# Layer 1 result stores issued in chunk pairs: four-slot S1 ring at a new arena offset, two store semaphores, and store counts unified in stored_before

A Trainium2 kernel in raw Bass, reviewed for correctness before it was run.

## The reference

~~~python
import numpy as np
import jax
import jax.numpy as jnp
def _softmax(x, axis=-1):
    return jax.nn.softmax(x, axis=axis)
def _gelu(x):
    return jax.nn.gelu(x, approximate=True)
def _silu(x):
    return jax.nn.silu(x)
def _sigmoid(x):
    return jax.nn.sigmoid(x)
def _layernorm(x, axis=-1, eps=1e-05):
    m = jnp.mean(x, axis=axis, keepdims=True)
    v = jnp.var(x, axis=axis, keepdims=True)
    return (x - m) / jnp.sqrt(v + eps)
def _scatter_add(tgt, idx, src, axis=0):
    return tgt.at[idx].add(src)
def _segment_sum(src, seg, n):
    return jax.ops.segment_sum(src, seg, n)
kernel_name = 'mk_gnn_resnorm_d4_gnn_r16_d47cf1'
def setup_inputs(seed: int=0):
    np.random.seed(seed)
    _w = jnp.asarray
    def _rec_inputs():
        import jax
        import jax.numpy as jnp
        _gk = jax.random.key(seed)
        x = -0.000202 + 1 * jax.random.normal(jax.random.fold_in(_gk, 1), (6250, 64), jnp.float32)
        _s = jax.random.randint(jax.random.fold_in(_gk, 2), (50000,), 0, 6250, jnp.int32)
        _d = jax.random.randint(jax.random.fold_in(_gk, 3), (50000,), 0, 6250, jnp.int32)
        _loop = jnp.arange(6250, dtype=jnp.int32)
        src = jnp.concatenate([_s, _d, _loop])
        dst = jnp.concatenate([_d, _s, _loop])
        _o = jnp.argsort(dst, stable=True)
        src = src[_o]
        dst = dst[_o]
        edge_type_16 = jax.random.randint(jax.random.fold_in(_gk, 13), (106250,), 0, 16, jnp.int32)
        edge_type_8 = jax.random.randint(jax.random.fold_in(_gk, 14), (106250,), 0, 8, jnp.int32)
        return (x, src, dst, edge_type_16, edge_type_8)
    x, src, dst, edge_type_16, edge_type_8 = _rec_inputs()
    def _L0_gnn_setup():
        import jax, jax.numpy as jnp
        import numpy as np
        N_NODES = 6250
        N_EDGES = 62500
        D_IN = 64
        D_OUT = 64
        N_RELS = 16
        key = jax.random.key(seed)
        k1, k2, k3, k4, k5 = jax.random.split(key, 5)
        feat = jax.random.normal(k1, (N_NODES, D_IN), dtype=jnp.float32)
        weight = jax.random.normal(k2, (N_RELS, D_IN, D_OUT), dtype=jnp.float32) * 0.05
        src = jax.random.randint(k3, (N_EDGES,), 0, N_NODES)
        dst = jax.random.randint(k4, (N_EDGES,), 0, N_NODES)
        etypes = jax.random.randint(k5, (N_EDGES,), 0, N_RELS)
        return {'feat': feat, 'weight': weight, 'src': src, 'dst': dst, 'etypes': etypes}
    _L0_gnn_all = _L0_gnn_setup()
    _L0_gnn_in = {k: v for k, v in _L0_gnn_all.items() if k in ('weight',)}
    del _L0_gnn_all
    def _L1_gnn_setup():
        import jax, jax.numpy as jnp
        import numpy as np
        N_NODES = 3125
        N_EDGES = 50000
        FEAT_DIM = 64
        key = jax.random.key(seed)
        k1, k2, k3 = jax.random.split(key, 3)
        x = jax.random.normal(k1, (N_NODES, FEAT_DIM), dtype=jnp.float32)
        beta = jnp.ones((1,), dtype=jnp.float32)
        row_index = jnp.sort(jax.random.randint(k2, (N_EDGES,), 0, N_NODES, dtype=jnp.int32))
        col_index = jax.random.randint(k3, (N_EDGES,), 0, N_NODES, dtype=jnp.int32)
        return {'x': x, 'beta': beta, 'row_index': row_index, 'col_index': col_index}
    _L1_gnn_all = _L1_gnn_setup()
    _L1_gnn_in = {k: v for k, v in _L1_gnn_all.items() if k in ('beta',)}
    del _L1_gnn_all
    def _L2_gnn_setup():
        import jax, jax.numpy as jnp
        import numpy as np
        N = 3125
        E = 50000
        H = 6
        F_IN = 64
        F_OUT = 64
        NEG_SLOPE = 0.2
        key = jax.random.key(seed)
        k1, k2, k3, k4, k5 = jax.random.split(key, 5)
        x = jax.random.normal(k1, (N, F_IN), jnp.float32)
        edge_idx = jax.random.randint(k2, (2, E), 0, N, dtype=jnp.int64)
        scale = 1.0 / np.sqrt(F_IN)
        W_l = jax.random.normal(k3, (F_IN, H * F_OUT), jnp.float32) * scale
        W_r = jax.random.normal(k4, (F_IN, H * F_OUT), jnp.float32) * scale
        att = jax.random.normal(k5, (H, F_OUT), jnp.float32) * scale
        bias = jnp.zeros((F_OUT,), jnp.float32)
        return {'x': x, 'edge_idx': edge_idx, 'W_l': W_l, 'W_r': W_r, 'att': att, 'bias': bias}
    _L2_gnn_all = _L2_gnn_setup()
    _L2_gnn_in = {k: v for k, v in _L2_gnn_all.items() if k in ('W_l', 'W_r', 'att', 'bias')}
    del _L2_gnn_all
    def _L3_gnn_setup():
        import jax, jax.numpy as jnp
        import numpy as np
        N_NODES = 6250
        N_EDGES = 100000
        IN_FEAT = 64
        OUT_FEAT = 64
        NUM_RELS = 8
        NUM_BASES = 2
        key = jax.random.key(seed)
        k_feat, k_w, k_c, k_lw, k_src, k_dst, k_et = jax.random.split(key, 7)
        feat = jax.random.normal(k_feat, (N_NODES, IN_FEAT), dtype=jnp.float32)
        bound = 1.0 / np.sqrt(IN_FEAT)
        W = jax.random.uniform(k_w, (NUM_BASES, IN_FEAT, OUT_FEAT), dtype=jnp.float32, minval=-bound, maxval=bound)
        coeff = jax.random.normal(k_c, (NUM_RELS, NUM_BASES), dtype=jnp.float32)
        h_bias = jnp.zeros((OUT_FEAT,), dtype=jnp.float32)
        loop_weight = jax.random.normal(k_lw, (IN_FEAT, OUT_FEAT), dtype=jnp.float32) * (1.0 / np.sqrt(IN_FEAT))
        src = jax.random.randint(k_src, (N_EDGES,), 0, N_NODES, dtype=jnp.int32)
        dst = jax.random.randint(k_dst, (N_EDGES,), 0, N_NODES, dtype=jnp.int32)
        etypes = jax.random.randint(k_et, (N_EDGES,), 0, NUM_RELS, dtype=jnp.int32)
        return {'feat': feat, 'W': W, 'coeff': coeff, 'h_bias': h_bias, 'loop_weight': loop_weight, 'src': src, 'dst': dst, 'etypes': etypes}
    _L3_gnn_all = _L3_gnn_setup()
    _L3_gnn_in = {k: v for k, v in _L3_gnn_all.items() if k in ('W', 'coeff', 'h_bias', 'loop_weight')}
    del _L3_gnn_all
    return {'x': x, 'src': src, 'dst': dst, 'edge_type_16': edge_type_16, 'edge_type_8': edge_type_8, 'L0_gnn_weight': _L0_gnn_in['weight'], 'L1_gnn_beta': _L1_gnn_in['beta'], 'L2_gnn_W_l': _L2_gnn_in['W_l'], 'L2_gnn_W_r': _L2_gnn_in['W_r'], 'L2_gnn_att': _L2_gnn_in['att'], 'L2_gnn_bias': _L2_gnn_in['bias'], 'L3_gnn_W': _L3_gnn_in['W'], 'L3_gnn_coeff': _L3_gnn_in['coeff'], 'L3_gnn_h_bias': _L3_gnn_in['h_bias'], 'L3_gnn_loop_weight': _L3_gnn_in['loop_weight']}
def reference(x, src, dst, edge_type_16, edge_type_8, L0_gnn_weight, L1_gnn_beta, L2_gnn_W_l, L2_gnn_W_r, L2_gnn_att, L2_gnn_bias, L3_gnn_W, L3_gnn_coeff, L3_gnn_h_bias, L3_gnn_loop_weight):
    import jax
    import jax.numpy as jnp
    def _L0_gnn_ref(feat, weight, src, dst, etypes):
        import jax, jax.numpy as jnp
        import numpy as np
        N_NODES = 6250
        N_EDGES = 62500
        D_IN = 64
        D_OUT = 64
        N_RELS = 16
        h = feat[src]
        n_rels = weight.shape[0]
        e, d_out = (h.shape[0], weight.shape[2])
        def step(m, rw):
            r, w_r = rw
            mask = jnp.where(etypes == r, 1.0, 0.0).astype(h.dtype)
            m = m + mask[:, None] * (h @ w_r)
            return (m, None)
        m0 = jnp.zeros((e, d_out), dtype=h.dtype)
        m, _ = jax.lax.scan(step, m0, (jnp.arange(n_rels), weight))
        out = jax.ops.segment_sum(m, dst, num_segments=feat.shape[0])
        return out
    def _L1_gnn_ref(x, beta, row_index, col_index):
        import jax, jax.numpy as jnp
        import numpy as np
        N_NODES = 3125
        N_EDGES = 50000
        FEAT_DIM = 64
        N = x.shape[0]
        eps = 1e-08
        xn = x * jax.lax.rsqrt(jnp.sum(x * x, axis=-1, keepdims=True) + eps)
        att = beta[0] * jnp.sum(xn[row_index] * xn[col_index], axis=-1)
        m = jax.ops.segment_max(att, row_index, num_segments=N)
        m = jnp.where(jnp.isfinite(m), m, 0.0)
        e = jnp.exp(att - m[row_index])
        denom = jax.ops.segment_sum(e, row_index, num_segments=N)
        alpha = e / jnp.maximum(denom[row_index], 1e-16)
        out = jax.ops.segment_sum(alpha[:, None] * x[col_index], row_index, num_segments=N)
        return out
    def _L2_gnn_ref(x, edge_idx, W_l, W_r, att, bias):
        import jax, jax.numpy as jnp
        import numpy as np
        N = 3125
        E = 50000
        H = 6
        F_IN = 64
        F_OUT = 64
        NEG_SLOPE = 0.2
        n = x.shape[0]
        loops = jnp.arange(n, dtype=edge_idx.dtype)
        src = jnp.concatenate([edge_idx[0], loops])
        dst = jnp.concatenate([edge_idx[1], loops])
        gl = (x @ W_l).reshape(n, H, F_OUT)
        gr = (x @ W_r).reshape(n, H, F_OUT)
        s = jax.nn.leaky_relu(gl[src] + gr[dst], NEG_SLOPE)
        e = jnp.einsum('ehf,hf->eh', s, att)
        m = jax.ops.segment_max(e, dst, num_segments=n)
        p = jnp.exp(e - m[dst])
        denom = jax.ops.segment_sum(p, dst, num_segments=n)
        alpha = p / (denom[dst] + 1e-16)
        msg = alpha[:, :, None] * gl[src]
        out = jax.ops.segment_sum(msg, dst, num_segments=n)
        out = out.mean(axis=1) + bias
        return jax.nn.selu(out)
    def _L3_gnn_ref(feat, W, coeff, h_bias, loop_weight, src, dst, etypes):
        import jax, jax.numpy as jnp
        import numpy as np
        N_NODES = 6250
        N_EDGES = 100000
        IN_FEAT = 64
        OUT_FEAT = 64
        NUM_RELS = 8
        NUM_BASES = 2
        n_nodes, in_feat = feat.shape
        num_bases = coeff.shape[1]
        out_feat = W.shape[-1]
        msg = coeff[etypes][:, :, None] * feat[src][:, None, :]
        agg = jax.ops.segment_sum(msg, dst, num_segments=n_nodes)
        h = agg.reshape(n_nodes, num_bases * in_feat) @ W.reshape(num_bases * in_feat, out_feat)
        h = h + h_bias
        h = h + feat @ loop_weight
        return h
    edge_index = jnp.stack([src, dst])
    x = _layernorm(x + _L0_gnn_ref(x, L0_gnn_weight, src, dst, edge_type_16), axis=-1)
    x = _layernorm(x + _L1_gnn_ref(x, L1_gnn_beta, src, dst), axis=-1)
    x = _layernorm(x + _L2_gnn_ref(x, edge_index, L2_gnn_W_l, L2_gnn_W_r, L2_gnn_att, L2_gnn_bias), axis=-1)
    x = _layernorm(x + _L3_gnn_ref(x, L3_gnn_W, L3_gnn_coeff, L3_gnn_h_bias, L3_gnn_loop_weight, src, dst, edge_type_8), axis=-1)
    return x
_drawn_inputs = setup_inputs
def setup_inputs(seed=0):
    import zlib
    import numpy as np
    out = dict(_drawn_inputs(seed))
    spreads = {'L2_gnn_bias': (0.0, 0.1), 'L3_gnn_h_bias': (0.0, 0.295)}
    factors = {}
    for name, (base, spread) in spreads.items():
        noise = np.random.default_rng([zlib.crc32(name.encode()), seed]).standard_normal(out[name].shape)
        drawn = base * np.exp(spread * noise) if base else spread * noise
        out[name] = jnp.asarray(drawn.astype(out[name].dtype))
    for name, factor in factors.items():
        out[name] = (out[name] * factor).astype(out[name].dtype)
    return out
~~~

## The kernel before

This version passed the check below.

Parts that the change does not touch are left out, as marked.

~~~python
import math
from contextlib import ExitStack
import concourse.bass as bass
from concourse import mybir
P = 128
D = 64
N = 6250
NL = 49
NN = P * NL
E = 106250
NC = 832
EP = P * NC
CH = 16
NCH = NC // CH
R0 = 16
R3 = 8
NBS = 2
H = 6
HW = H * 65
RW = HW + H
R1 = 65 + D
BIG = 1e30
SKIP = 200000.0
GN = 7
NG = NL // GN
NB = (NN + 511) // 512
HV = 4
NX = 6
N1 = 5
NGR = CH // 4
FR = 5
N0 = 8
RA = 4
LAM, ALP = 1.0507009873554805, 1.6732632423543772
HF = ((1999, 8), (1361, 9), (1733, 7), (1117, 10), (1871, 6), (1553, 9))
TWINS = [(a_, b_) for a_ in range(len(HF)) for b_ in range(a_)]
NPR = len(TWINS)
class Chain:
    def __init__(self, e, sem):
        self.e, self.sem, self.n = e, sem, 0
    def up(self, ins):
        ins.then_inc(self.sem, 1)
        self.n += 1
    def hold(self):
        if self.n:
            self.e.wait_ge(self.sem, self.n)
    def then(self, make):
        self.hold()
        self.up(make())
def gathered_before(L, b):
    late = sum(16 * CH // 2 for n in (N0, N1)[0:L] if b == (NCH - 1) % n)
    return sum(16 * CH // h * len(range(b // h, NCH, n)) for n, h in ((N0, 1), (N1, 1), (NX, 2), (4, 1))[0:L] if b // h < n) - late
def stored_before(L, b):
    late = sum(m for l, (m, n) in enumerate(((16, N0), (16, 3), (48, 2))[0:L]) if b == (NCH - 1) % n)
    return sum(16 * len(range(b, NCH, n)) for n in (N0, 3, 2, 3)[0:L] if b < n) + late
def bc(a, shape):
    return a.broadcast_to(shape)
def pairs_of(l0, n):
    return [(l0 + i, min(2, n - i), i // 2) for i in range(0, n, 2)]
def build(nc, x, src, dst, et16, et8, w0, beta, wl, wr, att, bias2, w3, coeff, hbias, loopw, out):
    F32 = mybir.dt.float32
    I32 = mybir.dt.int32
    BF16 = mybir.dt.bfloat16
    ALU = mybir.AluOpType
    ACT = mybir.ActivationFunctionType
    AX = mybir.AxisListType.X
    def dram(name, shape, dt=F32):
        return nc.dram_tensor(name, shape, dt).ap()
    y0 = dram("y0", (NN * R0, D))
    xt3 = dram("xt3", (NN, D))
    s0 = dram("s0", (EP + 1, D))
    s1 = dram("s1", (EP + 1, 66))
    s2 = dram("s2", (EP + 1, RW))
    s3 = dram("s3", (EP + 1, NBS * D))
# ... lines 75 to 79 left out
    with ExitStack() as ctx:
# ... lines 81 to 87 left out
        names += [f"{n}{k}" for k in range(2) for n in ("hoh", "hpe", "cnt", "rv", "rp")]
        names += ["el", "ep", "ec", "tl", "late", "lin0", "rz", "rt", "ra", "ry", "rb", "rc"]
        names += ["gx", "cx", "st", "sc", "co", "cf"]
        names += [f"g_{i}" for i in range(2 * NX)] + [f"s_{i}" for i in range(N0)]
        names += [f"ys{i}" for i in range(4)] + [f"nod_{i}" for i in range(2)]
        S = {n: ctx.enter_context(nc.semaphore("k_" + n)) for n in names}
        def sb(name, shape, dt=F32):
            return ctx.enter_context(nc.sbuf_tensor(name, shape, dt))
# ... lines 96 to 101 left out
        X = sb("X", [P, NL, D])
        R = sb("R", [P, NL, D])
# ... lines 104 to 108 left out
        KH = sb("KH", [P, P])
        LOH = sb("LOH", [P, NL])
# ... lines 111 to 123 left out
        WB = sb("WB", [P, D])
        LW = sb("LW", [P, 2, D])
        WLR = sb("WLR", [P, H * D])
        WS = sb("WS", [D, H * D])
# ... lines 128 to 131 left out
        att3 = sb("att3", [P, 3])
        co = sb("co", [P, R3 * 2])
        b2 = sb("b2", [P, D])
        b3 = sb("b3", [P, D])
# ... lines 136 to 141 left out
        ARENA = 38400
        AR = sb("AR", [P, ARENA])
# ... lines 144 to 154 left out
        PS = [ctx.enter_context(nc.psum_tensor(f"ps{i}", [P, 512], F32)) for i in range(8)]
# ... lines 156 to 163 left out
        def chunk_view(st, c):
            return st[0:EP, :].rearrange("(p j) d -> p j d", j=NC)[:, c * CH:(c + 1) * CH, :].rearrange("p j d -> p (j d)")
        def columns_view(st, at, n):
            return st[0:EP, :].rearrange("(p j) d -> p j d", j=NC)[:, at:at + n, :].rearrange("p j d -> p (j d)")
        def columns_of(tab, sl, lo, hi):
# ... lines 169 to 171 left out
        AF = AR[:, 0:NC * 2].bitcast(I32)
# ... lines 173 to 193 left out
        HS = arena(20000, len(HF), NC).bitcast(I32)
        HD = arena(20000 + len(HF) * NC, len(HF), NC).bitcast(I32)
# ... lines 196 to 199 left out
        IO = arena(5000, NN).bitcast(I32)
        CN = arena(5000 + NN, NN)
        JJ = arena(5000 + 2 * NN, NN)
        RR = arena(5000 + 3 * NN, NC, 4).bitcast(I32)
# ... lines 204 to 207 left out
        def resort_v(e, c, k, swap):
            cols = (Dd[:], Si[:], e16t, e8t) if swap else (Si[:], Dd[:], e16t, e8t)
            for i, col in enumerate(cols):
                c.then(lambda: v.tensor_copy(RR[:, :, i], col))
            c.then(lambda: v.tensor_copy(Df, RR[:, :, 1]))
# ... lines 213 to 401 left out
        NBUF = 4
        GB = arena(13200, NBUF, CH * D)
        def lin_at(c, j):
            return 16 * c + j
        def ring0(c):
            b = c % N0
            return arena(33000 + b * CH * D if b < FR else 13200 + (b - FR) * CH * D, CH, D)
        UN0 = [(c, 0, CH) for c in range(FR, NCH - 1)] + [(NCH - 1, 0, CH // 2), (NCH - 1, CH // 2, CH // 2)]
        TT0 = arena(9100, 2, CH * D)
        def raised(sem, L):
            n = {"gx": len(UN0), "cx": len(UN0), "st": len(UN0), "co": len(UN0), "sc": scans_upto(UN0, D, len(UN0))}[sem]
            return n + ({"gx": NCH, "cx": NCH, "st": NCH - 1, "co": NCH + 1, "sc": NCH}[sem] if L > 1 else 0)
        def t0v(i):
            n = UN0[i][2]
# ... lines 416 to 418 left out
        def scans_upto(units, width, i):
            return sum(n * width // 512 for c, j0, n in units[0:i])
        def gates_a(bank, at, n):
            return s.copy(bank[:].rearrange("p (d j) -> p d j", j=n)[:, :, 1:n],
# ... lines 423 to 429 left out
        def turned0_a(e, i):
            c, j0, n = UN0[i]
            e.wait_ge(S["late" if j0 else f"g_{c % N0}"], 16 * n if j0 else 16 * CH * (c // N0) + 16 * n)
            if i >= 2:
                e.wait_ge(S["st"], i)
            s.copy(t0v(i), ring0(c)[:, j0:j0 + n, :].rearrange("p j d -> p d j")).then_inc(S["cx"], 1)
        def summed0_a(e, i):
            c, j0, n = UN0[i]
            e.wait_ge(S["sc"], scans_upto(UN0, D, i + 1))
            s.copy(ring0(c)[:, j0:j0 + n, :], t0v(i).rearrange("p d j -> p j d")).then_inc(S["co"], 1)
        def carry0_v(e, i):
            c, j0, n = UN0[i]
# ... lines 442 to 457 left out
        def linear_chunk_g(e, tab, idx, c):
            b = c % N0
            buf = ring0(c)
            if c >= N0:
                e.wait_ge(S[f"s_{b}"], 16 * (c // N0))
                if c - N0 + 1 < FR:
                    e.wait_ge(S["lin0"], lin_at(c - N0 + 1, 0))
                elif c - N0 + 1 == FR:
                    e.wait_ge(S["st"], 1)
            for j in range(CH):
# ... lines 468 to 473 left out
                gather(buf[:, j, :], tab, idx[:, c * CH + j:c * CH + j + 1],
                       "late" if c == NCH - 1 and j >= CH // 2 else f"g_{b}")
        def linear_chunk_v(e, c):
            buf, prev = ring0(c), ring0(c - 1)
# ... lines 478 to 486 left out
        def linear_chunk_y(e, st, c):
            if c < FR:
                e.wait_ge(S["lin0"], lin_at(c, CH - 1))
                load(e, columns_view(st, c * CH, CH), ring0(c).rearrange("p j d -> p (j d)"), f"s_{c % N0}")
            for i, (cu, j0, n) in enumerate(UN0):
                if cu == c:
                    e.wait_ge(S["co"], i + 1)
                    load(e, columns_view(st, c * CH + j0, n), ring0(c)[:, j0:j0 + n, :].rearrange("p j d -> p (j d)"),
                         f"s_{c % N0}")
        Tl0 = t0v(len(UN0) - 1)[:, :, CH // 2 - 1]
        Z0 = arena(20000, 2, CH * RA * D)
        zT0 = arena(28192, 2, 1024)
        WAB = arena(30300, 2, RA * D)
# ... lines 500 to 503 left out
        YB = ((4, 5), (6, 1))
# ... lines 505 to 558 left out
                yield (ring0(c)[:, at:at + 2, :], PS[YB[u % 2][h]][:].rearrange("p (j b d) -> p j b d", j=2, b=RA)[:, :, b, :],
                       bc(mb0[:, c * CH + at:c * CH + at + 2, b].unsqueeze(2), [P, 2, D]))
        def raw_first_a(e, u):
            e.wait_ge(S["ry"], u + 1)
            for o, y, m_ in raw_out(u, 0):
                s.copy(o, y).then_inc(S["rb"], 1)
        def raw_pick_v(e, u):
            e.wait_ge(S["ry"], u + 1)
            e.wait_ge(S["rb"], 2 * (u + 1))
            for b in range(1, RA):
                for h, (o, y, m_) in enumerate(raw_out(u, b)):
                    if b > 1:
                        e.wait_ge(S["rc"], 6 * u + 2 * (b - 2) + h + 1)
                    v.copy_predicated(o, m_, y).then_inc(S["rc"], 1)
        def stored_all(e, L, n):
            more = (16, 16, 48, 16)[L]
            for b in range(n):
                e.wait_ge(S[f"s_{b}"], stored_before(L, b) + 16 * len(range(b, NCH, n)) + (more if b == (NCH - 1) % n else 0))
        def node_gathers(L, q, NBt, st):
            nb = NBt[:, q % 2, :].rearrange("p (l d) -> p l d", l=GN)
            for i in range(GN):
                gather(nb[:, i, :], st[:], endi[:, q * GN + i:q * GN + i + 1], f"nod_{q % 2}")
        def norm_v(e, c, y, o, stat, n=GN):
            sh = [P, n, D]
            mu, rs, sq = mus[:, 0:n], rss[:, 0:n], sqs[:, 0:n, :]
            c.then(lambda: v.reduce_sum(mu, y, AX))
            c.then(lambda: v.tensor_scalar(mu, mu, 1.0 / D, None, op0=ALU.mult))
            c.then(lambda: v.tensor_tensor(y, y, bc(mu.unsqueeze(2), sh), ALU.subtract))
            c.then(lambda: v.tensor_tensor(sq, y, y, ALU.mult))
            c.then(lambda: v.reduce_sum(rs, sq, AX))
            c.then(lambda: v.tensor_scalar(rs, rs, 1.0 / D, 1e-5, op0=ALU.mult, op1=ALU.add))
            e.wait_ge(*stat)
            c.then(lambda: v.reciprocal(rs, rs))
# ... lines 592 to 656 left out
            e.wait_ge(S["pmd"], 2 + q)
            c.then(lambda: v.tensor_tensor(nb, nb, PS[q][:, 0:GN * D].rearrange("p (l d) -> p l d", l=GN), ALU.add))
            c.then(lambda: v.tensor_tensor(nb, nb, X[:, sl, :], ALU.add))
            norm_v(e, c, nb, X[:, sl, :], (S["na"], 2 * q + 1))
            c.then(lambda: v.tensor_tensor(sq, X[:, sl, :], X[:, sl, :], ALU.mult))
            c.then(lambda: v.reduce_sum(rs, sq, AX))
            c.then(lambda: v.tensor_scalar(rs, rs, 1e-8, None, op0=ALU.add))
            e.wait_ge(S["na"], 2 * q + 2)
            c.then(lambda: v.reciprocal(rs, rs))
            c.then(lambda: v.tensor_copy(xts[:, sl, 0:D], X[:, sl, :]))
            c.then(lambda: v.tensor_copy(xts[:, sl, D], rs))
            c.then(lambda: v.tensor_scalar(mu, rs, bet[:], None, op0=ALU.mult))
            c.then(lambda: v.tensor_tensor(zz[:, sl, :], X[:, sl, :], bc(mu.unsqueeze(2), [P, GN, D]), ALU.mult))
        G1 = arena(0, N1, CH * R1)
        TM1 = arena(35200, CH, D)
        S1 = arena(10500, 3, CH * 66)
        e1, m1 = arena(13700, CH), arena(13720, CH)
        mf1 = arena(13740, CH)
        pf1 = arena(13760, 2, CH + 1)
        pw1 = PS[4][:, 0:2 * (CH + 1)].rearrange("p (k j) -> p k j", k=2)
        xi1 = arena(13800, R1)
        TX1 = arena(31000, 2, CH * D)
        SUM1 = arena(33100, 2, CH * 65)
        def g1v(c):
            return G1[:, c % N1, :].rearrange("p (j d) -> p j d", j=CH)
        def gx1(c):
            return PS[5 + c % 3]
        def sum1(c):
            return SUM1[:, c % 2, :].rearrange("p (d j) -> p d j", j=CH)
        def tx1(c):
            return TX1[:, c % 2, :].rearrange("p (d j) -> p d j", j=CH)
        def q1_at(c):
            return 5 * c + 3 if c else 0
        def f1_at(c, i):
            if c < 3:
                return 4 * c + i + 1
            return 12 + (c - 3) + (i + 1 if c == NCH - 1 else i == 3)
        def xf1(c, k):
            return PS[2 * (c % 2) + k][:].rearrange("p (d j) -> p d j", j=CH)
        def gates1_a(e, c):
            if c >= 3:
                e.wait_ge(S["sc"], raised("sc", 1) + c - 2)
            else:
                e.wait_ge(S["init"], 16)
            gates_a(gx1(c), c * CH, CH).then_inc(S["gx"], 1)
        def summed1_a(e, c):
            e.wait_ge(S["sc"], raised("sc", 1) + c + 1)
            if c >= 3:
                e.wait_ge(S[f"s_{c % 3}"], stored_before(1, c % 3) + 16 * (c // 3))
            n = CH // 2 if c == NCH - 1 else CH
            Sv = S1[:, c % 3, :].rearrange("p (j d) -> p j d", j=CH)
            for j in range(0, CH, n):
                s.copy(Sv[:, j:j + n, 0:65], sum1(c)[:, :, j:j + n].rearrange("p d j -> p j d")).then_inc(S["co"], 1)
        def g1_chunk(e, c, general):
            if c >= N1:
                e.wait_ge(S["p1"], c - N1 + 1)
            if general:
                for j in range(CH):
                    gather(g1v(c)[:, j, :], xt1, Si[:, c * CH + j:c * CH + j + 1], "to")
                e.wait_ge(S["to"], 16 * CH * (c + 1))
            for j in range(CH):
                sem = "late" if c == NCH - 1 and j >= CH // 2 else f"g_{c % N1}"
                if general:
                    gather(g1v(c)[:, j, 65:R1], xd, Dd[:, c * CH + j:c * CH + j + 1], sem)
                else:
                    gather(g1v(c)[:, j, :], xt1, Si[:, c * CH + j:c * CH + j + 1], sem)
        def fill1(e, c, i):
            if i == 0:
                e.wait_ge(S[f"g_{c % N1}"], gathered_before(1, c % N1) + 16 * CH * (c // N1 + 1) - (16 * CH // 2 if c == NCH - 1 else 0))
                if c == NCH - 1:
                    e.wait_ge(S["late"], 16 * CH)
                e.wait_ge(S["gx"], raised("gx", 1) + c + 1)
                m = v.scalar_tensor_tensor(out=tx1(c), in0=bc(gx1(c)[:, 0:CH].unsqueeze(1), [P, D, CH]), scalar=0.5,
                                           in1=g1v(c)[:, :, 65:R1].rearrange("p j d -> p d j"),
                                           op0=ALU.is_lt, op1=ALU.mult)
            elif i == 1 and c == 0:
                e.wait_ge(S["xdi"], 16)
                m = v.tensor_copy(tx1(0)[:, :, 0], xi1[:, 65:R1])
            elif i == 1:
                for k in range(2):
                    m = v.copy_predicated(tx1(c)[:, 32 * k:32 * k + 32, 0], bc(gi[:, c * CH:c * CH + 1], [P, 32]),
                                          xf1(c - 1, k)[:, :, CH - 1])
            else:
                m = v.tensor_tensor_scan(PS[2 * (c % 2) + i - 2][:], gx1(c)[:], TX1[:, c % 2, (i - 2) * 512:(i - 1) * 512], 0.0,
                                         ALU.mult, ALU.add)
            if c < 3 or c == NCH - 1 or i == 3:
                m.then_inc(S["f1"], 1)
        def soft1(e, c, i):
            Gv = g1v(c)
            Sv = S1[:, c % 3, :].rearrange("p (j d) -> p j d", j=CH)
            Sp = S1[:, (c - 1) % 3, :].rearrange("p (j d) -> p j d", j=CH)
            pe_ = pf1[:, c % 2, :]
            if i == 7 and c == 0:
                return
            if i <= 1:
                m = v.tensor_tensor(TM1[:, :, 32 * i:32 * i + 32], Gv[:, :, 32 * i:32 * i + 32],
                                    xf1(c, i).rearrange("p d j -> p j d"), ALU.mult)
            elif i == 2:
                m = v.reduce_sum(e1, TM1, AX)
            elif i == 3:
                m = v.tensor_tensor(e1, e1, Gv[:, :, D], ALU.mult)
            elif i == 4:
                m = v.tensor_tensor_scan(mf1, Bn[:, c * CH:(c + 1) * CH], e1, Sp[:, CH - 1, 65:66] if c else -BIG,
                                         ALU.add, ALU.max)
            elif i == 5:
                m = v.tensor_tensor_scan(m1[:, ::-1], Bn[:, c * CH + 1:(c + 1) * CH + 1][:, ::-1], mf1[:, ::-1],
                                         -BIG, ALU.add, ALU.max)
            elif i == 6:
                m = v.tensor_tensor(pe_[:, 0:CH], e1, m1, ALU.subtract)
            elif i == 7:
                m = v.scalar_tensor_tensor(out=pe_[:, CH:CH + 1], in0=Sp[:, CH - 1, 65:66], scalar=Bn[:, c * CH:c * CH + 1],
                                           in1=m1[:, 0:1], op0=ALU.add, op1=ALU.subtract)
            else:
                if c >= 3:
                    e.wait_ge(S[f"s_{c % 3}"], stored_before(1, c % 3) + 16 * (c // 3))
                m = v.tensor_copy(Sv[:, :, 65], m1)
            if c in (0, NCH - 1) or i in (2, 3, 4, 5, 7):
                m.then_inc(S["q1"], 1)
        def soft1_done(c, i):
            return q1_at(c) + (i + 1 if c in (0, NCH - 1) else (2, 3, 4, 5, 7).index(i) + 1)
        def exp1_a(e, c):
            n_ = CH + 1 if c else CH
            e.wait_ge(S["q1"], soft1_done(c, 7 if c else 6))
            s.activation(pw1[:, c % 2, 0:n_], pf1[:, c % 2, 0:n_], ACT.Exp)
            s.activation(pf1[:, c % 2, 0:n_], pf1[:, c % 2, 0:n_], ACT.Exp).then_inc(S["x1"], 1)
        def px1(e, c):
            Gv = g1v(c)
            pe_ = pw1[:, c % 2, 0:CH]
            e.wait_ge(S["x1"], c + 1)
            v.tensor_tensor(sum1(c)[:, 0:D, :].rearrange("p d j -> p j d"), Gv[:, :, 0:D],
# ... lines 787 to 799 left out
        KE = arena(15400, P)
        LOE = arena(15600, NL)
# ... lines 802 to 853 left out
        def step1_all(e, c):
            e.wait_ge(S["p1"], c + 1)
            step1(e, c, 0)
            if c:
                e.wait_ge(S["st"], raised("st", 1) + c)
            for i in range(1, 4):
                step1(e, c, i)
        def layer1_v(e):
# ... lines 862 to 867 left out
            for c in range(NCH - 2):
# ... lines 869 to 878 left out
                if c:
                    e.wait_ge(S["st"], raised("st", 1) + c)
                elif far:
                    e.wait_ge(S["f1"], f1_at(c + 2, 0))
# ... lines 883 to 897 left out
                e.wait_ge(S["q1"], soft1_done(c + 1, 5))
                for i in (6, 7, 8):
                    soft1(e, c + 1, i)
            px1(e, NCH - 2)
            step1_all(e, NCH - 2)
            fill1_all(e, NCH - 1)
            soft1_all(e, NCH - 1)
            px1(e, NCH - 1)
            step1_all(e, NCH - 1)
        def layer1_g(e, general):
            e.wait_ge(S["xt"], 32 * NG)
            gather(xi1, xt1, Dd[:, 0:1], "xdi")
            for c in range(NCH):
                g1_chunk(e, c, general)
        def layer1_y(e):
            for c in range(NCH):
                n = CH // 2 if c == NCH - 1 else CH
                for j in range(0, CH, n):
                    e.wait_ge(S["co"], raised("co", 1) + c + 1 + j // n)
                    load(e, columns_view(s1, c * CH + j, n), S1[:, c % 3, j * 66:(j + n) * 66], f"s_{c % 3}")
        def mend_tiles(heads, base):
            aw = heads * 65
            o, tiles = base, []
            for shape in ((aw + heads,), (heads, P), (heads, P), (aw,), (heads,), (heads,), (heads,), (heads,), (heads,)):
                tiles.append(arena(o, *shape))
                n = 1
                for k in shape:
                    n *= k
                o += n
            return tiles
        def mend_max_v(e, c, L, Tl, heads, base, i):
            aw = heads * 65
            fr, dgm, mk, Ts, mseg, mc, Mx, w1, w2 = mend_tiles(heads, base)
            ml = Tl[:, aw:aw + heads]
            nb = (heads + 2) // 3
# ... lines 933 to 948 left out
        def mend_soft_v(e, c, L, Tl, heads, base):
            aw = heads * 65
            fr, dgm, mk, Ts, mseg, mc, Mx, w1, w2 = mend_tiles(heads, base)
            e.wait_ge(*((S["co"], raised("co", 2)) if L == 1 else (S["t2"], NC - 1)))
            e.wait_ge(S["ma"], 3 * L - 2)
            Tv = Tl[:, 0:aw].rearrange("p (h d) -> p h d", h=heads)
# ... lines 955 to 985 left out
        def mend_soft_a(e, L, heads, base):
            fr, dgm, mk, Ts, mseg, mc, Mx, w1, w2 = mend_tiles(heads, base)
            e.wait_ge(S["mv"], (L - 1) * 5 + heads + 1)
            s.activation(mseg, mseg, ACT.Exp).then_inc(S["ma"], 1)
            e.wait_ge(S["mv"], (L - 1) * 5 + heads + 4)
            s.activation(w1, w1, ACT.Exp).then_inc(S["ma"], 1)
            s.activation(w2, w2, ACT.Exp).then_inc(S["ma"], 1)
        def mend_row_g(e, L, st, heads, base, nbuf):
            stored_all(e, L, nbuf)
            gather(mend_tiles(heads, base)[0], st[:], fixg[:], "rowg")
        NG1 = arena(23400, 2, GN * 66)
        den = arena(24400, GN)
        xq = arena(24420, 2, 512)
        rl = arena(25500, 2, 3 * 512)
        eto = arena(28600, 2, 512)
        WP = arena(30000, 2, 3 * P)
        VP = arena(30800, 2, 32)
        K1 = 13
        T1 = S1[:, (NCH - 1) % 3, :].rearrange("p (j d) -> p j d", j=CH)[:, CH - 1, :]
        def nodes1_v(e, q):
            nb = NG1[:, q % 2, :].rearrange("p (l d) -> p l d", l=GN)
            sl = slice(q * GN, (q + 1) * GN)
            c = n1c
            e.wait_ge(S[f"nod_{q % 2}"], 1 * 16 * GN * len(range(q % 2, NG, 2)) + 16 * GN * (q // 2 + 1))
            e.wait_ge(S["ec"], q + 1)
            c.then(lambda: v.copy_predicated(nb[:, :, 0:65], bc(has1[:, sl].unsqueeze(2), [P, GN, 65]),
                                             CP1[:, q, :].rearrange("p (l d) -> p l d", l=GN)))
            c.then(lambda: v.tensor_scalar(den, nb[:, :, D], 1e-16, None, op0=ALU.max))
            c.then(lambda: v.reciprocal(den, den))
            c.then(lambda: v.tensor_tensor(nb[:, :, 0:D], nb[:, :, 0:D], bc(den.unsqueeze(2), [P, GN, D]), ALU.mult))
            c.then(lambda: v.tensor_tensor(nb[:, :, 0:D], nb[:, :, 0:D], X[:, sl, :], ALU.add))
            norm_v(e, c, nb[:, :, 0:D], X[:, sl, :], (S["na"], 2 * NG + q + 1))
        def own_t_t(e, q):
            e.wait_ge(S["n1"], K1 * (q + 1))
# ... lines 1020 to 1079 left out
        XS = arena(0, NX, CH * P)
# ... lines 1081 to 1217 left out
        A_ORDER = (0, 1, 2, 3, 4, 5, 6, 7, 16, 17, 8, 9, 10, 11, 12, 13, 14, 15)
        def soft2(e, c, i):
            Sp = s2v(c - 1)
            pq = pf2[:, c % 2, H * CH:H * CH + H]
            if c == 0 and i in (1, 5):
# ... lines 1223 to 1232 left out
            elif i == 1:
                m = v.scalar_tensor_tensor(out=eb[:, :, 0], in0=Sp[:, CH - 1, HW:], scalar=Bn[:, c * CH:c * CH + 1],
                                           in1=eb[:, :, 0], op0=ALU.add, op1=ALU.max)
            elif i == 2:
# ... lines 1237 to 1244 left out
            else:
                m = v.scalar_tensor_tensor(out=pq, in0=Sp[:, CH - 1, HW:], scalar=Bn[:, c * CH:c * CH + 1],
                                           in1=mb2[:, :, 0], op0=ALU.add, op1=ALU.subtract)
            m.then_inc(S["q2"], 1)
        def exp2_a(e, c):
# ... lines 1250 to 1255 left out
            if c >= 2:
                e.wait_ge(S[f"s_{c % 2}"], stored_before(2, c % 2) + 16 * (c // 2))
            if c >= 2:
                e.wait_ge(S["p2"], c)
# ... lines 1260 to 1266 left out
        def px2(e, c, k):
# ... lines 1268 to 1270 left out
            if k == 0:
                e.wait_ge(S["ax"], c + 1)
                if c >= 2:
                    e.wait_ge(S[f"s_{c % 2}"], stored_before(2, c % 2) + 16 * (c // 2))
            m = v.tensor_tensor(s2v(c)[:, cols, 0:n * 65].rearrange("p j (h d) -> p j h d", h=n)[:, :, :, 0:D],
                            bc(xsv(c)[:, cols, 0:D].unsqueeze(2), [P, 2, n, D]),
# ... lines 1277 to 1279 left out
        def px2_a(e, c, i):
            Sv, pe_ = s2v(c), p2v(c)
            if i == 0:
                if c >= 2:
                    e.wait_ge(S[f"s_{c % 2}"], stored_before(2, c % 2) + 16 * (c // 2))
                    e.wait_ge(S["p2"], c)
                e.wait_ge(S["ax"], c + 1)
                s.copy(Sv[:, :, 0:HW].rearrange("p j (h d) -> p j h d", h=H)[:, :, :, D].rearrange("p j h -> p h j"),
                       pe_)
                return
            j, h = divmod(i - 1, H - HV)
            h += HV
            m = s.activation(Sv[:, j, h * 65:h * 65 + D], xsv(c)[:, j, 0:D], ACT.Copy, scale=pe_[:, h, j:j + 1])
            if j % 2 and h == H - 1:
                m.then_inc(S["ap"], 1)
        def step2(e, c, j):
            if c == 0 and j == 0:
                return
            Sv = s2v(c)
            if j == 0 or (c == 0 and j == 1):
                e.wait_ge(S["p2"], c + 1)
# ... lines 1301 to 1304 left out
            if j == 0:
                m = v.tensor_tensor(Sv[:, 0, 0:HW], Sv[:, 0, 0:HW], tmp2.rearrange("p h d -> p (h d)"), ALU.add)
            else:
                m = v.scalar_tensor_tensor(out=Sv[:, j, 0:HW], in0=Sv[:, j - 1, 0:HW],
# ... lines 1309 to 1385 left out
        U = arena(20200, 2, GN * H * D)
        TU = arena(28400, GN, H * D)
# ... lines 1388 to 1390 left out
        RO = arena(36000, GN, D)
        KW, KF, HT = 10, 9, 3
# ... lines 1393 to 1447 left out
        UB = [(b0, min(4, 3 * GN - b0)) for b0 in range(0, 3 * GN, 4)]
# ... lines 1449 to 1520 left out
        CW3 = PS[0][:, 192:192 + 2 * NBS * CH].rearrange("p (k b j) -> p k b j", k=2, b=NBS)
        cov = co[:].rearrange("p (r b) -> p b r", b=NBS)
        Tl3 = SUM3[:, (len(UN3) - 1) % 2, 0:CH // 2 * W3].rearrange("p (x j) -> p x j", j=CH // 2)[:, :, CH // 2 - 1]
        xtl = arena(8000, 2, 512)
# ... lines 1525 to 1532 left out
        def gates3_a(e, i):
            c, j0, n = UN3[i]
            e.wait_ge(S["init"], 20 if n == CH else 21)
            if n == CH and i >= 2:
                e.wait_ge(S["sc"], raised("sc", 3) + scans_upto(UN3, W3, i - 1))
            gates_a(gx3(i), c * CH + j0, n).then_inc(S["gx"], 1)
        def summed3_a(e, i):
            c, j0, n = UN3[i]
            e.wait_ge(S["sc"], raised("sc", 3) + scans_upto(UN3, W3, i + 1))
            if c >= 3:
                e.wait_ge(S[f"s_{c % 3}"], stored_before(3, c % 3) + 16 * (c // 3))
            s.copy(s3v(c)[:, j0:j0 + n, :], sum3(i).rearrange("p x j -> p j x")).then_inc(S["co"], 1)
        def weight3_v(e, i, k):
            c, j0, n = UN3[i]
# ... lines 1547 to 1559 left out
        def basis_chunk_g(e, c):
# ... lines 1561 to 1564 left out
            for j in range(CH):
                gather(buf[:, j, :], xt3, Si[:, c * CH + j:c * CH + j + 1],
                       "late" if c == NCH - 1 and j >= CH // 2 else f"g_{b}")
        def basis_v(e, i):
            c, j0, n = UN3[i]
            b = c % NBUF
            at = c * CH + j0
            rows = GB[:, b, :].rearrange("p (j d) -> p j d", j=CH)[:, j0:j0 + n, :]
            more = i + 1 < len(UN3)
            if j0:
                e.wait_ge(S["late"], 16 * CH + 16 * n)
            else:
                e.wait_ge(S[f"g_{b}"], gathered_before(3, b) + 16 * CH * (c // NBUF) + 16 * n)
            e.wait_ge(S["cf"], 2 + 3 * (i + 1))
            if i >= 2:
                e.wait_ge(S["co"], raised("co", 3) + i - 1)
            v.tensor_tensor(sum3(i).rearrange("p (b d) j -> p j b d", b=NBS), bc(rows.unsqueeze(2), [P, n, NBS, D]),
                            bc(CW3[:, i % 2, :, 0:n].rearrange("p b j -> p j b").unsqueeze(3), [P, n, NBS, D]),
                            ALU.mult).then_inc(S["m3"], 1)
            if more:
                weight3_v(e, i + 1, 0)
            e.wait_ge(S["m3"], i + 1)
            if i:
                e.wait_ge(S["sc"], raised("sc", 3) + scans_upto(UN3, W3, i))
                v.scalar_tensor_tensor(out=sum3(i)[:, :, 0], in0=sum3(i - 1)[:, :, UN3[i - 1][2] - 1],
                                       scalar=gf[:, at:at + 1], in1=sum3(i)[:, :, 0],
                                       op0=ALU.mult, op1=ALU.add).then_inc(S["st"], 1)
            if more:
                weight3_v(e, i + 1, 1)
            if i:
                e.wait_ge(S["st"], raised("st", 3) + i)
            e.wait_ge(S["gx"], raised("gx", 3) + i + 1)
            for k in range(n * W3 // 512):
                part = SUM3[:, i % 2, k * 512:(k + 1) * 512]
                v.tensor_tensor_scan(part, gx3(i)[:], part, 0.0, ALU.mult, ALU.add).then_inc(S["sc"], 1)
                if more and k == 0:
                    weight3_v(e, i + 1, 2)
        def basis_chunk_y(e, i):
            c, j0, n = UN3[i]
            e.wait_ge(S["co"], raised("co", 3) + i + 1)
            load(e, columns_view(s3, c * CH + j0, n), s3v(c)[:, j0:j0 + n, :].rearrange("p j d -> p (j d)"), f"s_{c % 3}")
        def turn3_t(e, q):
            if q:
# ... lines 1608 to 1642 left out
        def pieces_before(q):
            return sum((n + 3) // 4 for l0, n in G3[0:q])
        def ends3(q):
            return 3 * 16 * GN * len(range(q % 2, NG, 2)) + 16 * sum(n for l0, n in G3[q % 2:q + 1:2])
        def ends3_g(q):
            l0, n = G3[q]
            for i in range(n):
                gather(NG3[:, q % 2, i * P:(i + 1) * P], s3[:], endi[:, l0 + i:l0 + i + 1], f"nod_{q % 2}")
        def last3_t(e):
            e.wait_ge(S["sc"], raised("sc", 3) + scans_upto(UN3, W3, len(UN3)))
            t.transpose(PS[2][:, 0:P], Tl3, ident[:]).then_inc(S["pmd"], 1)
            e.wait_ge(S["ata"], 1)
# ... lines 1655 to 1697 left out
        def _(e):
# ... lines 1699 to 1718 left out
            load(e, att3[:], attf.rearrange("(c q) -> q c", c=3), "wts")
            load(e, co[:], coeff.rearrange("r b -> (r b)").partition_broadcast(P), "wts")
            load(e, WB[:], w3.rearrange("b i o -> (b i) o"), "wts")
            e.wait_ge(S["init"], 9)
# ... lines 1723 to 1730 left out
            load(e, s3[EP:EP + 1, :], zrow[0:1, 0:NBS * D], "zrow")
            load(e, s1[EP:EP + 1, :], zr1[:], "zrow")
            load(e, s2[EP:EP + 1, :], zrow[:], "zrow")
            e.wait_ge(S["init"], 4)
# ... lines 1735 to 1769 left out
            for i in range(len(UN3)):
                basis_chunk_y(e, i)
            for q, (l0, n) in enumerate(G3):
                sl = slice(l0, l0 + n)
                e.wait_ge(S["n3"], K3 * (q + 1))
                load(e, rows_view(out, sl), X[:, sl, :].rearrange("p l d -> p (l d)"), "outd")
            e.wait_ge(S["outd"], 16 * len(G3))
        def first_nodes_g(e):
            e.wait_ge(S["zrow"], 64)
            e.wait_ge(S["rv0"], 5)
            stored_all(e, 0, N0)
            node_gathers(0, 0, NG0, s0)
            for q in range(1, NG):
                if q >= 2:
                    e.wait_ge(S["n0"], K0 * (q - 2) + 10)
                node_gathers(0, q, NG0, s0)
        def second_nodes_g(e):
            mend_row_g(e, 1, s1, 1, 14000, 3)
            node_gathers(1, 0, NG1, s1)
            for q in range(1, NG):
                if q >= 2:
                    e.wait_ge(S["n1"], K1 * (q - 1))
                node_gathers(1, q, NG1, s1)
        @block.gpsimd
        def _(e):
            e.wait_ge(S["init"], 1)
            g.affine_select(out=ident[:], in_=ones[:], compare_op=ALU.is_equal, fill=0.0, base=0, pattern=[[-1, P]],
                            channel_multiplier=1).then_inc(S["pl"], 1)
            g.affine_select(out=lower[:], in_=ones[:], compare_op=ALU.is_gt, fill=0.0, base=0, pattern=[[1, P]],
                            channel_multiplier=-1).then_inc(S["pl"], 1)
            g.iota(hi98, [[1, 98]], base=0, channel_multiplier=0).then_inc(S["pl"], 1)
            g.iota(pidx, [[0, 1]], base=0, channel_multiplier=1).then_inc(S["pl"], 1)
            g.iota(lo64, [[1, 64]], base=0, channel_multiplier=0).then_inc(S["pl"], 1)
# ... lines 1803 to 1834 left out
            with e.If(oneway2 == 0):
                second_nodes_g(e)
                layer2_g(e, False)
            mend_row_g(e, 2, s2, H, B2, 2)
            e.wait_ge(S["fr"], 1)
            scatter(s2[:], mend_tiles(H, B2)[0], fixs[:], "rows")
# ... lines 1841 to 1855 left out
        def _(e):
# ... lines 1857 to 1922 left out
            gates3_a(e, 0)
            for i, (c, j0, n) in enumerate(UN3):
                if c in range(3, 3 + 6 * NG, 6):
                    turn3_a(e, c // 6)
# ... lines 1927 to 1969 left out
        def _(e):
# ... lines 1971 to 2079 left out
            for i in range(6):
                mend_max_v(e, vc, 1, T1, 1, 14000, i)
            mend_soft_v(e, vc, 1, T1, 1, 14000)
            for q in range(NG):
                ended_v(e, q)
# ... lines 2085 to 2133 left out
            vc.hold()
            e.wait_ge(S["sc"], raised("sc", 3) + scans_upto(UN3, W3, len(UN3)))
            e.wait_ge(S["pmd"], 10)
            for q in range(NG):
# ... lines 2138 to 2209 left out
_INS = ["x", "src", "dst", "edge_type_16", "edge_type_8", "L0_gnn_weight", "L1_gnn_beta", "L2_gnn_W_l", "L2_gnn_W_r",
        "L2_gnn_att", "L2_gnn_bias", "L3_gnn_W", "L3_gnn_coeff", "L3_gnn_h_bias", "L3_gnn_loop_weight"]
def kernel(**inputs):
# ... lines 2213 to 2217 left out
    for name in _INS:
# ... lines 2219 to 2228 left out
        args.append(nc.dram_tensor("in_" + name, a.shape, mybir.dt.from_np(a.dtype), kind="ExternalInput").ap())
    args.append(nc.dram_tensor("out_0", (NN, D), mybir.dt.float32, kind="ExternalOutput").ap())
# ... lines 2231 to 2234 left out
~~~

## The change

Layer 1 used to write each 16-column chunk of results to `s1` with its own DMA from a three-slot ring. This version gives `S1` four slots at arena offset 25500, so that two neighbouring slots go out in one store of twice the size, alternating between `s_0` and `s_1`. The last two chunks keep the finer split so that the tail stays short. `stored_before` is adjusted to the new per-layer counts, and `stored_all` now takes its target from it directly instead of keeping its own table of extras.

~~~diff
--- before.py
+++ after.py
@@ -50,10 +50,10 @@
 def gathered_before(L, b):
     late = sum(16 * CH // 2 for n in (N0, N1)[0:L] if b == (NCH - 1) % n)
     return sum(16 * CH // h * len(range(b // h, NCH, n)) for n, h in ((N0, 1), (N1, 1), (NX, 2), (4, 1))[0:L] if b // h < n) - late
 def stored_before(L, b):
-    late = sum(m for l, (m, n) in enumerate(((16, N0), (16, 3), (48, 2))[0:L]) if b == (NCH - 1) % n)
-    return sum(16 * len(range(b, NCH, n)) for n in (N0, 3, 2, 3)[0:L] if b < n) + late
+    late = sum(m for l, (m, n) in enumerate(((16, N0), (32, 2), (48, 2))[0:L]) if b == (NCH // 2 - 1 if l == 1 else NCH - 1) % n)
+    return sum(16 * len(range(b, k, n)) for k, n in ((NCH, N0), (NCH // 2, 2), (NCH, 2), (NCH, 3))[0:L] if b < n) + late
 def bc(a, shape):
     return a.broadcast_to(shape)
 def pairs_of(l0, n):
     return [(l0 + i, min(2, n - i), i // 2) for i in range(0, n, 2)]
@@ -570,11 +570,10 @@
                     if b > 1:
                         e.wait_ge(S["rc"], 6 * u + 2 * (b - 2) + h + 1)
                     v.copy_predicated(o, m_, y).then_inc(S["rc"], 1)
         def stored_all(e, L, n):
-            more = (16, 16, 48, 16)[L]
             for b in range(n):
-                e.wait_ge(S[f"s_{b}"], stored_before(L, b) + 16 * len(range(b, NCH, n)) + (more if b == (NCH - 1) % n else 0))
+                e.wait_ge(S[f"s_{b}"], stored_before(L + 1, b))
         def node_gathers(L, q, NBt, st):
             nb = NBt[:, q % 2, :].rearrange("p (l d) -> p l d", l=GN)
             for i in range(GN):
                 gather(nb[:, i, :], st[:], endi[:, q * GN + i:q * GN + i + 1], f"nod_{q % 2}")
@@ -668,9 +667,9 @@
             c.then(lambda: v.tensor_scalar(mu, rs, bet[:], None, op0=ALU.mult))
             c.then(lambda: v.tensor_tensor(zz[:, sl, :], X[:, sl, :], bc(mu.unsqueeze(2), [P, GN, D]), ALU.mult))
         G1 = arena(0, N1, CH * R1)
         TM1 = arena(35200, CH, D)
-        S1 = arena(10500, 3, CH * 66)
+        S1 = arena(25500, 4, CH * 66)
         e1, m1 = arena(13700, CH), arena(13720, CH)
         mf1 = arena(13740, CH)
         pf1 = arena(13760, 2, CH + 1)
         pw1 = PS[4][:, 0:2 * (CH + 1)].rearrange("p (k j) -> p k j", k=2)
@@ -700,12 +699,12 @@
                 e.wait_ge(S["init"], 16)
             gates_a(gx1(c), c * CH, CH).then_inc(S["gx"], 1)
         def summed1_a(e, c):
             e.wait_ge(S["sc"], raised("sc", 1) + c + 1)
-            if c >= 3:
-                e.wait_ge(S[f"s_{c % 3}"], stored_before(1, c % 3) + 16 * (c // 3))
+            if c >= 4:
+                e.wait_ge(S[f"s_{c // 2 % 2}"], stored_before(1, c // 2 % 2) + 16 * (c // 4))
             n = CH // 2 if c == NCH - 1 else CH
-            Sv = S1[:, c % 3, :].rearrange("p (j d) -> p j d", j=CH)
+            Sv = S1[:, c % 4, :].rearrange("p (j d) -> p j d", j=CH)
             for j in range(0, CH, n):
                 s.copy(Sv[:, j:j + n, 0:65], sum1(c)[:, :, j:j + n].rearrange("p d j -> p j d")).then_inc(S["co"], 1)
         def g1_chunk(e, c, general):
             if c >= N1:
@@ -742,10 +741,10 @@
             if c < 3 or c == NCH - 1 or i == 3:
                 m.then_inc(S["f1"], 1)
         def soft1(e, c, i):
             Gv = g1v(c)
-            Sv = S1[:, c % 3, :].rearrange("p (j d) -> p j d", j=CH)
-            Sp = S1[:, (c - 1) % 3, :].rearrange("p (j d) -> p j d", j=CH)
+            Sv = S1[:, c % 4, :].rearrange("p (j d) -> p j d", j=CH)
+            Sp = S1[:, (c - 1) % 4, :].rearrange("p (j d) -> p j d", j=CH)
             pe_ = pf1[:, c % 2, :]
             if i == 7 and c == 0:
                 return
             if i <= 1:
@@ -766,10 +765,10 @@
             elif i == 7:
                 m = v.scalar_tensor_tensor(out=pe_[:, CH:CH + 1], in0=Sp[:, CH - 1, 65:66], scalar=Bn[:, c * CH:c * CH + 1],
                                            in1=m1[:, 0:1], op0=ALU.add, op1=ALU.subtract)
             else:
-                if c >= 3:
-                    e.wait_ge(S[f"s_{c % 3}"], stored_before(1, c % 3) + 16 * (c // 3))
+                if c >= 4:
+                    e.wait_ge(S[f"s_{c // 2 % 2}"], stored_before(1, c // 2 % 2) + 16 * (c // 4))
                 m = v.tensor_copy(Sv[:, :, 65], m1)
             if c in (0, NCH - 1) or i in (2, 3, 4, 5, 7):
                 m.then_inc(S["q1"], 1)
         def soft1_done(c, i):
@@ -909,13 +908,16 @@
             gather(xi1, xt1, Dd[:, 0:1], "xdi")
             for c in range(NCH):
                 g1_chunk(e, c, general)
         def layer1_y(e):
-            for c in range(NCH):
+            for c in range(0, NCH - 2, 2):
+                e.wait_ge(S["co"], raised("co", 1) + c + 2)
+                load(e, columns_view(s1, c * CH, 2 * CH), S1[:, c % 4:c % 4 + 2, :].rearrange("p b x -> p (b x)"), f"s_{c // 2 % 2}")
+            for c in (NCH - 2, NCH - 1):
                 n = CH // 2 if c == NCH - 1 else CH
                 for j in range(0, CH, n):
                     e.wait_ge(S["co"], raised("co", 1) + c + 1 + j // n)
-                    load(e, columns_view(s1, c * CH + j, n), S1[:, c % 3, j * 66:(j + n) * 66], f"s_{c % 3}")
+                    load(e, columns_view(s1, c * CH + j, n), S1[:, c % 4, j * 66:(j + n) * 66], f"s_{c // 2 % 2}")
         def mend_tiles(heads, base):
             aw = heads * 65
             o, tiles = base, []
             for shape in ((aw + heads,), (heads, P), (heads, P), (aw,), (heads,), (heads,), (heads,), (heads,), (heads,)):
@@ -1000,9 +1002,9 @@
         eto = arena(28600, 2, 512)
         WP = arena(30000, 2, 3 * P)
         VP = arena(30800, 2, 32)
         K1 = 13
-        T1 = S1[:, (NCH - 1) % 3, :].rearrange("p (j d) -> p j d", j=CH)[:, CH - 1, :]
+        T1 = S1[:, (NCH - 1) % 4, :].rearrange("p (j d) -> p j d", j=CH)[:, CH - 1, :]
         def nodes1_v(e, q):
             nb = NG1[:, q % 2, :].rearrange("p (l d) -> p l d", l=GN)
             sl = slice(q * GN, (q + 1) * GN)
             c = n1c
@@ -1783,9 +1785,9 @@
                 if q >= 2:
                     e.wait_ge(S["n0"], K0 * (q - 2) + 10)
                 node_gathers(0, q, NG0, s0)
         def second_nodes_g(e):
-            mend_row_g(e, 1, s1, 1, 14000, 3)
+            mend_row_g(e, 1, s1, 1, 14000, 2)
             node_gathers(1, 0, NG1, s1)
             for q in range(1, NG):
                 if q >= 2:
                     e.wait_ge(S["n1"], K1 * (q - 1))
~~~

## The check

The check is the build for the chip, then a run in the instruction-level simulator with its race detector on. The run must end, and the outputs must be finite and agree with the reference within bounds. The ways it can end:

A. it passes
B. a data race: two accesses to the same memory (SBUF, PSUM or DRAM) that nothing orders, a PSUM bank conflict among them
C. a semaphore race: a wait that different increments can meet, or an increment or clear that is not ordered with a wait and can change what the wait sees
D. deadlock or hang: instructions wait on each other for ever, whether the build finds the cycle, the simulator stops, or the run times out
E. NaN or inf turns up in an output or on the way
F. wrong values: finite, but they differ from the reference by more than the check allows
G. a read of memory that was never written or still holds another tile's data, or an access out of bounds
H. the build refuses the kernel: no space, an operand or instruction that the hardware rules do not allow, or a check of the builder such as low-precision accumulation
I. the chip stops the program with an error

## The review, before the run

With `NCH` = 52, the risks are the new ring's counts, the new arena range, and every other layer that uses the rewritten count helpers.

**Layer 1 counts.** The pair loop runs c = 0, 2, …, 48, which is 25 stores. `s_0` gets 13 (208) and `s_1` gets 12 (192). Chunk 50 adds 16 and chunk 51 adds 32, both on `s_1`, giving 240. `stored_before` adds 208 for b = 0 and 208 + 32 = 240 for b = 1. These match.

**Slot reuse.** Slot c%4 was last stored by pair c//2 − 2, on semaphore `c // 2 % 2`. That is the (c//4)-th store on it, as the new waits in `summed1_a` and `soft1` say. Chunk 51 repeats chunk 50's wait, already satisfied on both engines. Safe.

**Pair readiness.** The store waits for `raised("co", 1) + c + 2`, so both chunks have been copied. Column 65 is written by the Vector engine before the scans that lead to `co`, as before. Both sides of the DMA are [128, 2112], and c%4 is 0 or 2, so the two slots are adjacent. Safe.

**Arena.** `S1` now covers 25500–29724.
- `Z0` and `zT0` belong to early layer 0 and are finished by then.
- `TX1` starts at 31000 and `WP` at 30000, so neither overlaps.
- `rl` (25500–28572) and `eto` (28600–29624) do overlap. Their visible use follows `n1`, which follows the `nod_` gathers, which follow `stored_all(e, 1, 2)`.
- `T1` sits in slot 3 at 29658–29724, past the end of `eto`.

This looks safe, although some users of the arena are not shown.

**Layers 0 and 2.** `stored_before(1, b)` still gives the extra 16 on `s_3`. `stored_before(3, b)` includes the 48 on `s_1`. `s_2` skips layers 1 and 2 in both the increments and the formula. Safe.

**Layer 3: the least trustworthy place.** The old `stored_all` had `more = (16, 16, 48, 16)[L]`, whose fourth entry covered layer 3. The new one waits for `stored_before(L + 1, b)`, which at L = 3 is `stored_before(4, b)`. The base tuple has four entries, but the late tuple `((16, N0), (32, 2), (48, 2))[0:L]` has only three. The extra 16 for layer 3 has been lost.

That extra is real. `Tl3` is cut at `CH // 2`, and `basis_v` has a `j0` branch on `late`, so chunk 51 is two units. `basis_chunk_y` stores each of them on `s_{c % 3}`, which is `s_0`. On `s_0`:
- Layers 0 to 2 leave 112 + 208 + 416 = 736.
- Layer 3 has 18 chunks but 19 stores, so the final value is 736 + 304 = 1040.
- The new wait asks for 736 + 288 = 1024.

The wait that should guard `ends3_g` therefore passes with one store outstanding. `ends3_g` gathers rows of `s3` through `endi`. The last half chunk holds columns 824–831 of all 128 partitions, and about 60 of the 6250 node ends should fall there. No other visible wait covers that store's completion.

The two half-chunk stores can both be in flight on `s_0`. The Trainium skill's "DMA: Bandwidth & Descriptors" says only the full increment proves that data has landed, and that DMAs in flight on one semaphore can fill each other's count. So either half could be the one missing.

The call with L = 3 is in lines not shown, but the old fourth entry and the need to guard `ends3_g` make it very likely. The direct consequence is a DRAM write of `s3` unordered with the gather's read. The same short wait could instead be reported as a semaphore race, since either half's increments can meet it. Stale rows could also give wrong values.

Numerics, dtypes and shapes are otherwise unchanged.

Chances: A 0.09, B 0.52, C 0.27, D 0.02, E 0.02, F 0.03, G 0.03, H 0.01, I 0.01.

Forecast: B

## The result

The version produced NaN or inf.

~~~text
NonfiniteError: s3 has 256 nan elements, 1.5625% of the runs that the gather moves
~~~

## The repair

A later version passed the same check. Against the failing version:

~~~diff
--- before.py
+++ after.py
@@ -45,19 +45,19 @@
         if self.n:
             self.e.wait_ge(self.sem, self.n)
     def then(self, make):
         self.hold()
         self.up(make())
 def gathered_before(L, b):
     late = sum(16 * CH // 2 for n in (N0, N1)[0:L] if b == (NCH - 1) % n)
     return sum(16 * CH // h * len(range(b // h, NCH, n)) for n, h in ((N0, 1), (N1, 1), (NX, 2), (4, 1))[0:L] if b // h < n) - late
 def stored_before(L, b):
-    late = sum(m for l, (m, n) in enumerate(((16, N0), (32, 2), (48, 2))[0:L]) if b == (NCH // 2 - 1 if l == 1 else NCH - 1) % n)
+    late = sum(m for l, (m, n) in enumerate(((16, N0), (32, 2), (48, 2), (16, 3))[0:L]) if b == (NCH // 2 - 1 if l == 1 else NCH - 1) % n)
     return sum(16 * len(range(b, k, n)) for k, n in ((NCH, N0), (NCH // 2, 2), (NCH, 2), (NCH, 3))[0:L] if b < n) + late
 def bc(a, shape):
     return a.broadcast_to(shape)
 def pairs_of(l0, n):
     return [(l0 + i, min(2, n - i), i // 2) for i in range(0, n, 2)]
 def build(nc, x, src, dst, et16, et8, w0, beta, wl, wr, att, bias2, w3, coeff, hbias, loopw, out):
     F32 = mybir.dt.float32
     I32 = mybir.dt.int32
     BF16 = mybir.dt.bfloat16
~~~

## Why

**The fault.** The change replaced the target in `stored_all` by `stored_before(L + 1, b)` and dropped its own table, `more = (16, 16, 48, 16)[L]`. That table had four entries, one per layer. The tuple that took over, `((16, N0), (32, 2), (48, 2))[0:L]`, has three. For L = 3 the call becomes `stored_before(4, b)`. The base tuple has an entry for layer 3, but the late tuple does not, so 16 is missing.

**The arithmetic on `s_0`.**
- Layer 0 stores chunks 0, 8, …, 48 there: 7 stores, 112.
- Layer 1 stores 13 pairs: 208.
- Layer 2 stores 26 chunks: 416.
- Layer 3 has 18 chunks with c % 3 = 0, from 0 to 51: 288.

The wait therefore asks for 1024. Chunk 51 is stored in two halves. `basis_chunk_y` issues one store per unit, on `f"s_{c % 3}"`, and 51 % 3 is 0. The 18 chunks thus make 19 stores, and the true final value is 1040.

**How the message comes about.** The wait can be met while 16 of the increments from chunk 51's two stores are still to come. The second half may not even have been issued then, since it first waits for its own `co` count. The gather then reads rows of `s3` that chunk 51's stores have not yet written.

`s3` is an internal DRAM tensor. The visible writes to it are these stores and the zero row `s3[EP:EP + 1, :]`, and each data row is written once. An unwritten row therefore holds the simulator's NaN fill.

The sizes agree. 256 elements are 1.5625% of 16384, which is 128 rows of `NBS * D` = 128 elements, the shape of one gather in `ends3_g`. So two whole rows were unwritten. A half chunk holds 8 of the 832 columns, so about 1.2 of 128 node ends are expected in it, and two is an ordinary count.

**The repair.** It adds `(16, 3)` as the fourth late entry. At l = 3 the condition is b == (NCH - 1) % 3, which is b = 0, so `stored_before(4, 0)` becomes 1040. Slices with L of 3 or less do not reach the new entry, so no other wait moves.

This cures the fault: the full sum of increments on `s_0` is now required before the gather. It also shows that the short wait came from a call of `stored_before` with L = 4, because no smaller L reads the fourth entry; in the printed code the caller that can make it is `stored_all` with L = 3. It is the only line changed. The four-slot ring, its arena offset, the pair stores and the `32` and `48` entries stay as they were and pass.

**Not settled.** The message does not say which half of chunk 51 was missing, which node group's gather tripped, or whether the race detector would have reported the same pair had the NaN check not stopped first.

## On a chip

It could do harm on a chip, depending on timing. The Trainium skill's "DMA: Bandwidth & Descriptors" says only the full completion count proves the data has landed, so the gather could read whatever HBM held in those rows and give wrong node results without an error. No chip run is shown.

## The review in hindsight

The review found the cause exactly: the missing fourth late entry, 1024 asked against 1040 raised on `s_0`, and the gather in `ends3_g`. It chose another letter, B, and gave E only 0.02.

The step that went wrong is "Stale rows could also give wrong values." It assumed that the unguarded rows held older finite data and that the race detector would speak first. It did not ask what bytes the gather would meet.

The code answers that. `s3 = dram("s3", (EP + 1, NBS * D))` is a fresh tensor, and `basis_chunk_y` writes each row once, so a row read too early was never written and reads as NaN in the simulator. The review's own estimate of about 60 node ends in the last half chunk means roughly one per 128-row gather, so gathers that ran before the store landed were likely to pick up a NaN.

## What to carry to other kernels

When a change folds a per-case table into a shared helper, check that every tuple in the helper has an entry for every case, because a slice such as `[0:L]` past the end shortens the sum silently. Compute the final value of each semaphore from the stores actually issued and compare it with the last wait. When a wait is short, ask what the early reader finds: in a float DRAM tensor written only once, such as `s3`, the simulator yields NaN rather than stale numbers.
